# A change to a kernel

A Trainium2 kernel in Tile for eight cores. Each change is traced through the code before it is run; then its result is given, and at the end why.

## The inputs

From the reference program:

~~~python
kernel_name = 'mk_conv_preact_d4_conv_nchw2048_r4_1588b6'
~~~

The reference program's inputs, by name, type and shape, before any split over the cores:

~~~text
x: bfloat16 [4, 512, 16, 32]
L0_conv_gate_w: bfloat16 [8, 512]
L0_conv_w1: bfloat16 [8, 1024, 512]
L0_conv_w2: bfloat16 [8, 512, 1024]
L0_conv_w3: bfloat16 [8, 1024, 512]
L1_conv_w3: bfloat16 [512, 1, 3]
L1_conv_w7: bfloat16 [512, 1, 7]
L1_conv_w15: bfloat16 [512, 1, 15]
L1_conv_w_mix: bfloat16 [32, 96]
L2_conv_w3: bfloat16 [512, 1, 3]
L2_conv_w7: bfloat16 [512, 1, 7]
L2_conv_w15: bfloat16 [512, 1, 15]
L2_conv_w_mix: bfloat16 [32, 96]
L3_conv_w3: bfloat16 [512, 1, 3]
L3_conv_w7: bfloat16 [512, 1, 7]
L3_conv_w15: bfloat16 [512, 1, 15]
L3_conv_w_mix: bfloat16 [32, 96]
~~~

## The kernel

This version passes the check below.

~~~python
import contextlib
import numpy as np
import concourse.bass as bass
from concourse import mybir
from concourse.libnrt import PhysicalAddress, get_dma_mask_from_physical, logical_to_physical_core_id
BF = mybir.dt.bfloat16
F32 = mybir.dt.float32
I32 = mybir.dt.int32
U32 = mybir.dt.uint32
ALU = mybir.AluOpType
ACT = mybir.ActivationFunctionType
AX = mybir.AxisListType
GROUPS = [list(range(8))]
NT = 2048
D = 512
F = 1024
W = 96
TL = 32
HP = TL + 8 * W
TAPS = (3, 7, 15)
JB = (2, 3, 5)
JU = (6, 10, 18)
J4 = (8, 12, 20)
NN = 76
NH = 12
NTOK = 304
def input_shard_spec():
    return {}
def _consts():
    p = np.arange(128)
    cb = np.zeros((128, 512), np.float32)
    cb[:, 0:128] = np.eye(128)
    cb[:, 128:256] = (p[:, None] > p[None, :])
    cb[:, 256:384] = 1.0
    cb[:, 384:512] = p[None, :]
    cf = np.zeros((128, 136), np.float32)
    cf[:, 0:128] = (p[:, None] // 16 == p[None, :] // 16) / 16.0
    cf[:, 128:136] = np.arange(8)[None]
    return cb, cf
def kernel(tc, ins, outs, dbg=None):
    nc = tc.nc
    V, S, PE, GP, SY = nc.vector, nc.scalar, nc.tensor, nc.gpsimd, nc.sync
    xin = ins["x"][:, :, :, :].rearrange("b t h d -> (b t) (h d)")
    cbn, cfn = _consts()
    import ml_dtypes
    btab = nc.inline_tensor(cbn.astype(ml_dtypes.bfloat16), name="btab")
    ftab = nc.inline_tensor(cfn, name="ftab")
    hm = np.ones((8, 128, NN), np.float32)
    hm[0::2, :, 0:NH] = 0.0
    htab = nc.inline_tensor(hm.reshape(8, 128 * NN), name="htab")
    with contextlib.ExitStack() as es:
        cp = es.enter_context(tc.sbuf_pool(name="cp", bufs=1))
        wk = es.enter_context(tc.sbuf_pool(name="wk", bufs=2))
        ps = es.enter_context(tc.psum_pool(name="ps", bufs=2))
        pid_s = SY.partition_id()
        ET = mybir.EngineType
        es.enter_context(tc.manual_schedule(engines={ET.PE, ET.Activation, ET.DVE, ET.Pool, ET.SP}))
        def evac(eng, out, in_):
            (S.copy if eng == "S" else V.tensor_copy)(out=out, in_=in_)
        x_own = cp.tile([128, 3, D], BF, name="x_own")
        SY.dma_start(x_own[:, 1:3, :], xin[bass.ds(pid_s * 256, 256), :].rearrange("(b p) d -> p b d", p=128))
        perm = cp.tile([128, 128], BF, name="perm")
        cb = cp.tile([128, 512], BF, name="cb")
        S.dma_start(cb[:], btab[:, :])
        cf = cp.tile([128, 136], F32, name="cf")
        S.dma_start(cf[:], ftab[:, :])
        gate = cp.tile([8, D], BF, name="gate")
        SY.dma_start(gate[:], ins["L0_conv_gate_w"][:, :])
        ident, tri, ones, iot = (cb[:, 128 * i:128 * i + 128] for i in range(4))
        gsum = cf[:, 0:128]
        iota8 = cf[:, 128:136]
        junk = cp.tile([128, 512], BF, name="junk", tag="Sel")
        V.memset(junk[:], 0.0)
        mhalf = cp.tile([128, 4], F32, name="mhalf")
        V.memset(mhalf[:], -0.5)
        onesn = cp.tile([128, 128], BF, name="onesn")
        GP.memset(onesn[:], 1.0 / 8192.0)
        epst = cp.tile([128, 1], F32, name="epst")
        GP.memset(epst[:], 1e-5)
        actw = wk.tile([128, 1], F32, name="actw")
        S.activation(out=actw[:], in_=mhalf[:, 0:1], func=ACT.Silu)
        w1r = cp.tile([128, 8, D], BF, name="w1r", tag="rawA")
        w32r = cp.tile([128, 2, 4096], BF, name="w32r", tag="rawBC")
        w3r = w32r[:, 0].rearrange("p (b d) -> p b d", b=8)
        w2r = w32r[:, 1].rearrange("p (b f) -> p b f", b=4)
        SY.dma_start(w1r[:], ins["L0_conv_w1"][bass.ds(pid_s, 1), :, :].rearrange("o (b p) d -> p (o b) d", p=128))
        SY.dma_start(w3r, ins["L0_conv_w3"][bass.ds(pid_s, 1), :, :].rearrange("o (b p) d -> p (o b) d", p=128))
        SY.dma_start(x_own[:, 0, :], xin[bass.ds((pid_s * 256 + (NT - 128)) % NT, 128), :])
        wmix = cp.tile([32, 3, 96], BF, name="wmix")
        traw = cp.tile([128, 3, 100], BF, name="traw")
        ROFF = (0, 12, 40)
        SOFF = (0, 24, 64)
        for l in range(3):
            SY.dma_start(wmix[:, l, :], ins[f"L{l+1}_conv_w_mix"][:, :])
            for s, k in enumerate(TAPS):
                SY.dma_start(traw[:, l, ROFF[s]:ROFF[s] + 4 * k].rearrange("p (h k) -> p h k", k=k), ins[f"L{l+1}_conv_w{k}"][:, :, :].rearrange("(h p) o k -> p h (o k)", p=128))
        SY.dma_start(w2r, ins["L0_conv_w2"][bass.ds(pid_s, 1), :, :].rearrange("o (b p) f -> p (o b) f", p=128))
        hmask = cp.tile([128, NN], F32, name="hmask")
        SY.dma_start(hmask[:], htab[bass.ds(pid_s, 1), :].rearrange("o (p f) -> (o p) f", p=128))
        RP = cp.tile([128, 4, 3, 136], BF, name="RP")
        GP.memset(RP[:], 0.0)
        Ts = {}
        TAGS = {(1, 0): "w3T", (1, 1): "w2T", (2, 0): "xs0", (2, 1): "w1T", (2, 2): "rawBC"}
        def t_alloc(l, s):
            T = Ts[l, s] = cp.tile([128, 16, J4[s], 32], BF, name=f"T{l}{s}", tag=TAGS.get((l, s), f"T{l}{s}"))
            GP.memset(T[:, :, 0:2, :], 0.0)
        wup = ps.tile([128, 512], F32, name="wup", tag="Y")
        def warm(n, w=512):
            for _ in range(n):
                PE.matmul(wup[:, 0:w], lhsT=junk[:, 0:128], rhs=junk[:, 0:w], start=True, stop=True)
        for a in range(4):
            V.tensor_copy(out=perm[:, 32 * a:32 * a + 32], in_=cb[:, 32 * (3 - a):32 * (3 - a) + 32])
        warm(8)
        t_alloc(0, 2)
        t_alloc(0, 1)
        gT = cp.tile([128, 4, 8], BF, name="gT")
        sg = cp.tile([128, 8], F32, name="sg")
        mrn = cp.tile([128, 3, 3], F32, name="mrn")
        Mk = cp.tile([128, 3, 8], BF, name="Mk")
        Wg = cp.tile([128, 3, 8], F32, name="Wg")
        def gating(bs, first):
            n = len(bs)
            sl_ = slice(bs[0], bs[0] + n)
            def t(name, shape, dt=F32):
                return wk.tile([128, n] + shape, dt, name=f"{name}{n}", bufs=1)
            if first:
                gtp = ps.tile([128, 4, 8], BF, name="gtp", tag="sm")
                for c in range(4):
                    PE.transpose(gtp[:, c, :], gate[:, 128 * c:128 * c + 128], ident[0:8, 0:8])
            xtp = ps.tile([128, 8, 128], BF, name="xtp", tag="Y")
            for i, b in enumerate(bs):
                for c in range(4):
                    PE.transpose(xtp[:, i * 4 + c, :], x_own[:, b, 128 * c:128 * c + 128], ident)
            if first:
                S.copy(out=gT[:], in_=gtp[:])
                warm(3)
            xT = wk.tile([128, 8, 128], BF, name="xT", bufs=1)
            S.copy(out=xT[:, 0:4 * n, :], in_=xtp[:, 0:4 * n, :])
            st6 = t("st6", [6])
            mv = t("mv", [2])
            for i, b in enumerate(bs):
                V.bn_stats(out=st6[:, i, :], in_=x_own[:, b, :])
                V.bn_aggr(out=mv[:, i, :], in_=st6[:, i, :])
            me = t("me", [2])
            V.tensor_copy(out=me[:, :, 0], in_=mv[:, :, 0])
            V.tensor_tensor(out=me[:, :, 1], in0=mv[:, :, 0], in1=mv[:, :, 0], op=ALU.mult)
            V.tensor_tensor(out=me[:, :, 1], in0=me[:, :, 1], in1=mv[:, :, 1], op=ALU.add)
            yield
            gps = ps.tile([128, 2 * n], F32, name="gps", tag="sm")
            PE.matmul(gps[:], lhsT=gsum, rhs=me[:].rearrange("p b k -> p (b k)"), start=True, stop=True)
            gm = t("gm", [2])
            V.tensor_copy(out=gm[:].rearrange("p b k -> p (b k)"), in_=gps[:])
            var = t("var", [])
            V.tensor_tensor(out=var[:], in0=gm[:, :, 0], in1=gm[:, :, 0], op=ALU.mult)
            V.tensor_scalar(out=mrn[:, sl_, 0], in0=gm[:, :, 0], scalar1=-1.0, scalar2=None, op0=ALU.mult)
            V.scalar_tensor_tensor(out=var[:], in0=gm[:, :, 1], scalar=1e-5, in1=var[:], op0=ALU.add, op1=ALU.subtract)
            GP.tensor_tensor(out=mrn[:, sl_, 1], in0=var[:], in1=mhalf[:, 0:n], op=ALU.pow)
            lg = ps.tile([128, 3, 8], F32, name="lg", tag="sm")
            if first:
                for c in range(4):
                    PE.matmul(lg[:, 2, :], lhsT=ones, rhs=gT[:, c, :], start=(c == 0), stop=(c == 3))
                V.tensor_copy(out=sg[:], in_=lg[:, 2, :])
            for i in range(n):
                for c in range(4):
                    PE.matmul(lg[:, i, :], lhsT=xT[:, i * 4 + c, :], rhs=gT[:, c, :], start=(c == 0), stop=(c == 3))
            m8 = t("m8", [8])
            ix = t("ix", [8], U32)
            lc = t("lc", [8])
            for i, b in enumerate(bs):
                V.scalar_tensor_tensor(out=lc[:, i, :], in0=sg[:], scalar=mrn[:, b, 0:1], in1=lg[:, i, :], op0=ALU.mult, op1=ALU.add)
            for i, b in enumerate(bs):
                V.max(out=m8[:, i, :], in_=lc[:, i, :])
            for i, b in enumerate(bs):
                V.max_index(out=ix[:, i, :], in_max=m8[:, i, :], in_values=lc[:, i, :])
            yield
            ixf = t("ixf", [2])
            V.tensor_copy(out=ixf[:], in_=ix[:, :, 0:2])
            tk = t("tk", [2, 8])
            V.tensor_tensor(out=tk[:], in0=iota8.unsqueeze(1).unsqueeze(1).broadcast_to([128, n, 2, 8]), in1=ixf[:].unsqueeze(3).broadcast_to([128, n, 2, 8]), op=ALU.is_equal)
            V.tensor_tensor(out=Mk[:, sl_, :], in0=tk[:, :, 0, :], in1=tk[:, :, 1, :], op=ALU.add)
            yield
            V.tensor_tensor(out=mrn[:, sl_, 2], in0=mrn[:, sl_, 0], in1=mrn[:, sl_, 1], op=ALU.mult)
            yield
            dd = t("dd", [])
            V.tensor_tensor(out=dd[:], in0=m8[:, :, 0], in1=m8[:, :, 1], op=ALU.subtract)
            V.tensor_tensor(out=dd[:], in0=dd[:], in1=mrn[:, sl_, 1], op=ALU.mult)
            th = t("th", [])
            S.activation(out=th[:], in_=dd[:], func=ACT.Tanh, scale=0.5)
            yield
            gw = t("gw", [2])
            for k in range(2):
                V.tensor_scalar(out=gw[:, :, k], in0=th[:], scalar1=0.5 - k, scalar2=0.5, op0=ALU.mult, op1=ALU.add)
            V.tensor_tensor(out=tk[:], in0=tk[:], in1=gw[:].unsqueeze(3).broadcast_to([128, n, 2, 8]), op=ALU.mult)
            V.tensor_tensor(out=Wg[:, sl_, :], in0=tk[:, :, 0, :], in1=tk[:, :, 1, :], op=ALU.add)
            yield
        w1T = cp.tile([128, 4, F], BF, name="w1T", tag="w1T")
        w3T = cp.tile([128, 4, F], BF, name="w3T", tag="w3T")
        w2T = cp.tile([128, 8, D], BF, name="w2T", tag="w2T")
        def wtile(wr, c2):
            tp = ps.tile([128, 2, 1024], BF, name="tpw", tag="A")
            for c in range(2):
                for fb in range(8):
                    PE.transpose(tp[:, c, 128 * fb:128 * fb + 128], wr[:, fb, 128 * (2 * c2 + c):128 * (2 * c2 + c) + 128], ident)
            return tp
        def wevac(wT, c2, c, tp, eng):
            evac(eng, wT[:, 2 * c2 + c, :], tp[:, c, :])
        def w2piece(i, eng):
            tp = ps.tile([128, 1024], BF, name="tpw2", tag="Y")
            for f in range(2):
                for db in range(4):
                    PE.transpose(tp[:, 512 * f + 128 * db:512 * f + 128 * db + 128], w2r[:, db, 128 * (2 * i + f):128 * (2 * i + f) + 128], ident)
            evac(eng, w2T[:, 2 * i:2 * i + 2, :].rearrange("p f d -> p (f d)"), tp[:])
        G0 = gating([1, 2], True)
        next(G0)
        next(G0)
        tpa = wtile(w1r[:], 0)
        wevac(w1T, 0, 0, tpa, "S")
        wevac(w1T, 0, 1, tpa, "S")
        next(G0)
        SC = ps.tile([128, 3, 8], F32, name="SC", tag="sm")
        PE.matmul(SC[:, 1:3, :], lhsT=tri, rhs=Mk[:, 1:3, :], start=True, stop=False, skip_group_check=True)
        PE.matmul(SC[:, 1, :], lhsT=ones, rhs=Mk[:, 2, :], start=False, stop=True, skip_group_check=True)
        tpb = wtile(w1r[:], 1)
        warm(2)
        sla = wk.tile([128, 2, 8], F32, name="sla", bufs=1)
        V.tensor_scalar(out=sla[:], in0=Mk[:, 1:3, :], scalar1=1000.0, scalar2=float(W - 1 - 1000), op0=ALU.mult, op1=ALU.add)
        next(G0)
        xn0 = cp.tile([128, 2, D], BF, name="xn0")
        def norm0(b):
            V.tensor_scalar(out=xn0[:, b, :], in0=x_own[:, 1 + b, :], scalar1=mrn[:, 1 + b, 1:2], scalar2=mrn[:, 1 + b, 2:3], op0=ALU.mult, op1=ALU.add)
        norm0(0)
        sl2 = wk.tile([128, 16, 2], BF, name="sl2", bufs=1)
        V.tensor_tensor(out=sl2[:], in0=sla[:].rearrange("p b e -> p (b e)").unsqueeze(2).broadcast_to([128, 16, 2]), in1=SC[:, 1:3, :].rearrange("p b e -> p (b e)").unsqueeze(2).broadcast_to([128, 16, 2]), op=ALU.subtract)
        P = cp.tile([128, 2, 8, W], BF, name="P", tag="P")
        for b in range(2):
            V.tensor_tensor(out=P[:, b].rearrange("p e (x y) -> p e x y", y=2),
                            in0=iot[:, 0:W].rearrange("p (x y) -> p x y", y=2).unsqueeze(1).broadcast_to([128, 8, W // 2, 2]),
                            in1=sl2[:, 8 * b:8 * b + 8, :].unsqueeze(2).broadcast_to([128, 8, W // 2, 2]), op=ALU.is_equal)
            if b == 0:
                norm0(1)
        xs = [cp.tile([128, 8, 2, W], BF, name=f"xs{z}", tag=f"xs{z}") for z in range(2)]
        xr = [cp.tile([128, 8, 2, W], BF, name=f"xr{z}", tag=f"xr{z}") for z in range(2)]
        with tc.collective(replica_groups=GROUPS, shared_outs=[xr[0][:], xr[1][:]], sems=2) as cc:
            incs = []
            for z in range(2):
                for ci in range(2):
                    c = 2 * z + ci
                    if ci:
                        dpa = ps.tile([128, 2, 512], F32, name="dpa", tag="A")
                    for eh in range(2):
                        if ci:
                            dpf = dpa[:, eh, 0:4 * W]
                        else:
                            dpf = ps.tile([128, 4 * W], F32, name="dp", tag="Y")[:]
                        for b in range(2):
                            PE.matmul(dpf, lhsT=xn0[:, b, 128 * c:128 * c + 128], rhs=P[:, b, 4 * eh:4 * eh + 4, :].rearrange("p e w -> p (e w)"), start=(b == 0), stop=(b == 1))
                        evac("SV"[eh], xs[z][:, 4 * eh:4 * eh + 4, ci, :], dpf.rearrange("p (e w) -> p e w", w=W))
                incs.append(cc.remote_dma_broadcast_einops(xr[z][:].rearrange("p s c w -> p s (c w)"), xs[z][:].rearrange("p s c w -> p s (c w)"), remote_sem=cc.sems[z], rearrange="R P S F -> S P R F"))
            for z in range(2):
                cc.wait_inc(cc.sems[z], incs[z], acquire=[xr[z][:]])
        for b in range(4):
            for s, K in enumerate(TAPS):
                GP.tensor_copy(out=RP[:, b, :, SOFF[s]:SOFF[s] + 4 * JU[s]].rearrange("p l (h u) -> p l h u", u=JU[s])[:, :, :, b:b + K],
                               in_=traw[:, :, ROFF[s]:ROFF[s] + 4 * K].rearrange("p l (h k) -> p l h k", k=K))
        wevac(w1T, 1, 0, tpb, "S")
        wevac(w1T, 1, 1, tpb, "V")
        for c2 in range(2):
            tpc = wtile(w3r, c2)
            wevac(w3T, c2, 0, tpc, "S")
            wevac(w3T, c2, 1, tpc, "V")
        G1 = gating([0], False)
        next(G1)
        wsel = cp.tile([128, 4, 408, 2], BF, name="wsel")
        def taps(h4):
            tp = ps.tile([128, 512], F32, name="tapp", tag="Y")
            for b in range(4):
                PE.matmul(tp[32 * b:32 * b + 32, 0:408], lhsT=ident[:, 32 * h4:32 * h4 + 32], rhs=RP[:, b].rearrange("p l n -> p (l n)"), start=True, stop=True, skip_group_check=True)
            S.copy(out=wsel[:, h4], in_=tp[:, 0:408].unsqueeze(2).broadcast_to([128, 408, 2]))
        wmT = cp.tile([128, 3, 3, 32], BF, name="wmT")
        mp = ps.tile([128, 9, 32], F32, name="mp", tag="sm")
        for i in range(9):
            for b in range(4):
                PE.matmul(mp[32 * b:32 * b + 32, i, :], lhsT=wmix[:, i // 3, 32 * (i % 3):32 * (i % 3) + 32], rhs=ident[0:32, 0:32], start=(i == 0), stop=(i == 8), skip_group_check=True)
        S.copy(out=wmT[:].rearrange("p l i c -> p (l i) c"), in_=mp[:])
        rel = cp.tile([128, 3, 8], F32, name="rel")
        yr2 = cp.tile([128, 2, 8, 256], BF, name="yr2", tag="rawA")
        yr = [yr2[:, z] for z in range(2)]
        ys = cp.tile([128, 2, 8, 256], BF, name="ys", tag="w1T")
        Sel = cp.tile([128, 8, 4, NN], BF, name="Sel", tag="Sel")
        sTb = {1: cp.tile([128, 8, 128], BF, name="sT1", tag="P"), 2: cp.tile([128, 8, 128], BF, name="sT2", tag="xs1"), 0: cp.tile([128, 8, 128], BF, name="sT0")}
        def sel_build(b, e4):
            for e in range(e4 * 4, e4 * 4 + 4):
                V.tensor_scalar(out=sTb[b][:, e, :], in0=iot, scalar1=rel[:, b, e:e + 1], scalar2=Wg[:, b, e:e + 1], op0=ALU.is_equal, op1=ALU.mult)
        def sel_piece(b, e4, eng):
            tp = ps.tile([128, 4, 128], BF, name="tp", tag="Y")
            for k in range(4):
                PE.transpose(tp[:, k, :], sTb[b][:, e4 * 4 + k, :], ident)
            n0, n1, t0 = (0, NH, 80) if b == 0 else (NH + 32 * (b - 1), NH + 32 * b, 0)
            evac(eng, Sel[:, e4 * 4:e4 * 4 + 4, :, n0:n1], tp[:, :, t0:].rearrange("p e (n a) -> p e a n", a=4))
        t_alloc(0, 0)
        t_alloc(1, 2)
        cch = tc.collective(replica_groups=GROUPS, shared_outs=[yr2[:]], sems=2)
        ccy = cch.__enter__()
        def t_chunks(l, eng, s):
            if (l, s) not in Ts:
                t_alloc(l, s)
            T = Ts[l, s]
            for h in range(16):
                r = (16 * s + h) % 3
                o0 = l * 136 + SOFF[s] + (h // 4) * JU[s]
                eng.tensor_tensor(out=T[:, h, 2:, :].rearrange("p u (x y) -> p u x y", y=2),
                                  in0=wsel[:, h % 4, o0:o0 + JU[s], :].unsqueeze(2).broadcast_to([128, JU[s], 16, 2]),
                                  in1=wmT[:, l, r, :].rearrange("p (x y) -> p x y", y=2).unsqueeze(1).broadcast_to([128, JU[s], 16, 2]), op=ALU.mult)
                yield 0.05 + 0.0176 * JU[s]
        def all_chunks(lst):
            for l, s in lst:
                yield from t_chunks(l, V, s)
        chunks = all_chunks([(0, 2), (0, 1), (0, 0), (1, 2)])
        def fill(us):
            while us > 0:
                c = next(chunks, None)
                if c is None:
                    return
                us -= c
        hT = cp.tile([128, 8, HP], BF, name="hT", tag="hT")
        GP.memset(hT[:, :, 0:TL], 0.0)
        HC = 4 * W
        SB = [(1, 0), (1, 1), (2, 0), (2, 1), (0, 0), (0, 1)]
        def extra(i):
            if i == 0:
                next(G1)
            if i == 1:
                next(G1)
            if i == 2:
                next(G1)
                PE.matmul(SC[:, 0, :], lhsT=tri, rhs=Mk[:, 0, :], start=True, stop=True, skip_group_check=True)
                next(G0)
                next(G1)
            if i == 3:
                for b0, b1, k in ((0, 1, TL - 1), (1, 3, TL + W - 1)):
                    V.tensor_scalar(out=rel[:, b0:b1, :], in0=SC[:, b0:b1, :], scalar1=-1.0, scalar2=float(k), op0=ALU.mult, op1=ALU.add)
                next(G0)
            if i == 4:
                next(G1)
            if i < 4:
                taps(i)
            if 4 <= i < 8:
                w2piece(i - 4, "SV"[i % 2])
            if 7 <= i < 13:
                sel_build(*SB[i - 7])
            if i == 4:
                list(t_chunks(2, GP, 0))
            if i == 8:
                list(t_chunks(2, GP, 2))
            if i in (5, 6, 7):
                fill(0.3)
            if i >= 13:
                fill(0.7)
        for f in range(8):
            for hh in range(2):
                pp = ps.tile([128, 2, 512], F32, name="pp", tag="A")
                for i, wT in enumerate((w1T, w3T)):
                    for c in range(4):
                        PE.matmul(pp[:, i, 0:HC].rearrange("p (s w) -> p s w", w=W), lhsT=wT[:, c, 128 * f:128 * f + 128], rhs=xr[c // 2][:, 4 * hh:4 * hh + 4, c % 2, :], start=(c == 0), stop=(c == 3))
                sl = wk.tile([128, HC], BF, name="sl", bufs=3)
                S.activation(out=sl[:], in_=pp[:, 0, 0:HC], func=ACT.Silu)
                V.tensor_tensor(out=hT[:, f, TL + hh * HC:TL + hh * HC + HC], in0=sl[:], in1=pp[:, 1, 0:HC], op=ALU.mult)
                extra(2 * f + hh)
        if True:
            cc = ccy
            incs = []
            for z in range(2):
                for d2 in range(4):
                    yp = ps.tile([128, 2, 256], F32, name="yp", tag="Y")
                    for k in range(2):
                        d = 2 * d2 + k
                        for f in range(8):
                            PE.matmul(yp[:, k, :], lhsT=hT[:, f, W * d:W * d + 128], rhs=w2T[:, f, 256 * z:256 * z + 256], start=(f == 0), stop=(f == 7))
                    evac("S", ys[:, z, 2 * d2:2 * d2 + 2, :], yp[:])
                    fill(1.6)
                incs.append(cc.remote_dma_broadcast_einops(yr[z], ys[:, z], remote_sem=cc.sems[z], rearrange="R P S F -> S P R F"))
            for z in range(2):
                cc.wait_inc(cc.sems[z], incs[z], acquire=[yr[z]])
        cch.__exit__(None, None, None)
        for i in range(6):
            sel_piece(*SB[i], "SV"[i % 2])
        fill(99)
        list(t_chunks(1, GP, 1))
        list(t_chunks(1, GP, 0))
        list(t_chunks(2, GP, 1))
        S.activation(out=actw[:], in_=hT[:, 7, 0:1], func=ACT.Sqrt, scale=0.0)
        cv5 = cp.tile([128, 5, 16, NN], BF, name="cv5", tag="hT")
        xb = cp.tile([128, 16, NN], BF, name="xb0", tag="P")
        sq = cv5[:, 4]
        stp = ps.tile([128, 2, NN], F32, name="stp", tag="sm")
        def square(xb, h0, h1, n0):
            S.activation(out=sq[:, h0:h1, n0:], in_=xb[:, h0:h1, n0:], func=ACT.Square)
        def stats(stp, xb, h0, h1, n0, first, last):
            for h in range(h0, h1):
                PE.matmul(stp[:, 0, n0:], lhsT=onesn[:], rhs=xb[:, h, n0:], start=(first and h == h0), stop=False, skip_group_check=True)
            for h in range(h0, h1):
                PE.matmul(stp[:, 1, n0:], lhsT=onesn[:], rhs=sq[:, h, n0:], start=False, stop=(last and h == h1 - 1), skip_group_check=True)
        identp = ident.rearrange("p (n a) -> p a n", a=4)
        cpts = []
        for z in range(2):
            cpt = ps.tile([128, 2, 512], F32, name="cpt", tag="A")
            cpts.append(cpt[:, :, 0:NTOK].rearrange("p c (a n) -> p c a n", a=4))
            for ci in range(2):
                cc_ = slice(128 * (2 * z + ci), 128 * (2 * z + ci) + 128)
                PE.matmul(cpts[z][:, ci, :, 0:NH], lhsT=x_own[:, 0, cc_], rhs=identp[:, :, 20:32], start=True, stop=False, skip_group_check=True)
                for b in range(2):
                    PE.matmul(cpts[z][:, ci, :, NH + 32 * b:NH + 32 * b + 32], lhsT=x_own[:, 1 + b, cc_], rhs=identp, start=False, stop=False, skip_group_check=True)
        xnat = cp.tile([128, 4, 4, NN], BF, name="xnat", tag="xr1")
        sqn = sq.rearrange("p (c a) n -> p c a n", a=4)
        for z in range(2):
            for ci in range(2):
                for e in range(8):
                    PE.matmul(cpts[z][:, ci].rearrange("p a n -> p (a n)"), lhsT=yr[z][:, e, 128 * ci:128 * ci + 128], rhs=Sel[:, e].rearrange("p a n -> p (a n)"), start=False, stop=(e == 7), skip_group_check=True)
                evac("SV"[ci], xnat[:, 2 * z + ci], cpts[z][:, ci])
            S.activation(out=sqn[:, 2 * z:2 * z + 2], in_=xnat[:, 2 * z:2 * z + 2], func=ACT.Square)
            for a in range(4):
                for hh in range(4):
                    q = 3 - a
                    evac("V", xb[32 * q:32 * q + 32, 8 * z + hh:8 * z + 8:4, :], xnat[32 * hh:32 * hh + 32, 2 * z:2 * z + 2, a, :])
        for z in range(2):
            for k, src in ((0, xnat), (1, sqn)):
                for ci in range(2):
                    for a in range(4):
                        PE.matmul(stp[:, k, :], lhsT=onesn[:], rhs=src[:, 2 * z + ci, a, :], start=(z + k + ci + a == 0), stop=(z + k + ci + a == 6), skip_group_check=True)
        if dbg is not None:
            SY.dma_start(dbg["x1"][:, :], xb[:].rearrange("p h n -> p (h n)"))
        for l in range(3):
            n0 = 4 * l
            nw = NN - n0
            ng = 19 - l
            red = wk.tile([128, 2, 19], F32, name="red")
            V.tensor_reduce(out=red[:, :, l:], in_=stp[:, :, n0:].rearrange("p k (g f) -> p k g f", f=4), axis=AX.X, op=ALU.add)
            m2 = wk.tile([128, 19], F32, name="m2")
            V.tensor_tensor(out=m2[:, l:], in0=red[:, 0, l:], in1=red[:, 0, l:], op=ALU.mult)
            vv = wk.tile([128, 19], F32, name="vv")
            V.tensor_tensor(out=vv[:, l:], in0=red[:, 1, l:], in1=m2[:, l:], op=ALU.subtract)
            rn = wk.tile([128, 19], F32, name="rn")
            S.activation(out=vv[:, l:], in_=vv[:, l:], func=ACT.Sqrt, bias=epst[:])
            V.reciprocal(out=rn[:, l:], in_=vv[:, l:])
            re = wk.tile([128, 2, 19, 4], BF, name="re")
            V.tensor_tensor(out=re[:, 0, l:, :], in0=hmask[:].rearrange("p (g f) -> p g f", f=4)[:, l:, :], in1=rn[:, l:].unsqueeze(2).broadcast_to([128, ng, 4]), op=ALU.mult)
            V.scalar_tensor_tensor(out=re[:, 1, l:, :], in0=red[:, 0, l:].unsqueeze(2).broadcast_to([128, ng, 4]), scalar=-1.0, in1=re[:, 0, l:, :], op0=ALU.mult, op1=ALU.mult)
            ref = re[:].rearrange("p k g f -> p k (g f)")
            xn = cv5[:, 2 + l % 2]
            for g2 in range(2):
                for k, op in ((0, ALU.mult), (1, ALU.add)):
                    for g in (2 * g2, 2 * g2 + 1):
                        hs = slice(4 * g, 4 * g + 4)
                        V.tensor_tensor(out=xn[:, hs, n0:], in0=(xn if k else xb)[:, hs, n0:], in1=ref[:, k, n0:].unsqueeze(1).broadcast_to([128, 4, nw]), op=op)
            n1 = n0 + 4
            if l < 2:
                xb2 = cv5[:, l]
                stp = ps.tile([128, 2, NN], F32, name="stp", tag="sm")
            else:
                xb2 = cp.tile([128, 16, NN], BF, name="xb3", tag="xr0")[:]
                of = outs[0][:, :, :, :].rearrange("b t h d -> (b t) (h d)").rearrange("(s n a) c -> n s a c", s=8, a=4)
                fo2 = cp.tile([64, 2, 4, 8, 32], BF, name="fo2", tag="Sel")
                fin0 = cp.tile([64, 8, 1024], BF, name="fin0", tag="T01")
                fin1 = cp.tile([64, 8, 1024], BF, name="fin1", tag="w3T")
                fin = [fin0, fin1]
                cco = es.enter_context(tc.collective(replica_groups=GROUPS, shared_outs=[fin0[:], fin1[:]], sems=2))
                def to_tokens(h0, nh, eng):
                    tp = ps.tile([64, 4, 128], F32, name="tpo", tag="Y")
                    for k in range(nh):
                        PE.matmul(tp[:, k, :], lhsT=xb2[:, h0 + k, NH:], rhs=perm[:], start=(k == 0), stop=(k == nh - 1), skip_group_check=True)
                    evac(eng, fo2[:, h0 // 8, :, h0 % 8:h0 % 8 + nh, :], tp[:, 0:nh].rearrange("p h (a d) -> p a h d", a=4))
                def send(z):
                    for arm in tc.SwitchCoreId([ET.Pool], n=256):
                        me = arm.logical % 8
                        phys = [logical_to_physical_core_id(arm.logical - me + r, arm.node_id_4) for r in range(8)]
                        masks = [get_dma_mask_from_physical(p, phys[0]) for p in phys]
                        to = PhysicalAddress.from_phys(phys[0], node_id=arm.node_id_4)
                        if me:
                            cco.remote_dma(fin[z][:, me, :], fo2[:, z].rearrange("p a h d -> p (a h d)"), remote_sem=cco.sems[z], pid=to.pnc, routing_id=to.rid, dma_engine_mask=masks[me])
                        else:
                            cco.wait_entry_barrier(synchronizes=[fin[z][:, 1:, :]])
                            cco.wait_inc(cco.sems[z], sum(bin(m).count("1") for m in masks[1:]), acquire=[fin[z][:, 1:, :]])
            for g in range(4):
                if g % 2 == 0:
                    cv = ps.tile([128, 2, 512], F32, name="cv", tag="A")
                cvg = cv[:, g % 2, 0:4 * NN].rearrange("p (h n) -> p h n", n=NN)
                first = True
                for hh in range(4):
                    if l == 2 and g >= 2 and hh == 1:
                        for h0 in ((0, 4), (8,))[g - 2]:
                            to_tokens(h0, 4, "S")
                        if g == 2:
                            send(0)
                    h = 4 * g + hh
                    o = cvg[:, hh, n1:]
                    for i3 in range(3):
                        i_ = 3 * h + i3
                        s, hs = i_ // 16, i_ % 16
                        J = JB[s]
                        Th = Ts[l, s][:, hs, :, :].rearrange("p u d -> p (u d)")
                        for j in range(J):
                            jj = J - 1 - j
                            rhs = xn[:, hs, n1 - j:NN - j]
                            PE.matmul(o, lhsT=Th[:, 128 * jj:128 * jj + 128], rhs=rhs, start=first, stop=(hh == 3 and i3 == 2 and jj == 0), skip_group_check=True)
                            first = False
                V.tensor_tensor(out=xb2[:, 4 * g:4 * g + 4, n1:], in0=cvg[:, :, n1:], in1=xb[:, 4 * g:4 * g + 4, n1:], op=ALU.add)
                if l == 2 and g == 3:
                    to_tokens(12, 2, "S")
                    to_tokens(14, 2, "V")
                    send(1)
                if l < 2:
                    square(xb2, 4 * g, 4 * g + 4, n1)
                    if g:
                        stats(stp, xb2, 4 * g - 4, 4 * g, n1, g == 1, False)
                    if g == 3:
                        stats(stp, xb2, 12, 16, n1, False, True)
            xb = xb2
            if dbg is not None:
                GP.memset(xb2[:, :, 0:n1], 0.0)
                SY.dma_start(dbg[f"x{l+2}"][:, :], xb2.rearrange("p h n -> p (h n)"))
        for z in range(2):
            with tc.If(pid_s == 0):
                SY.dma_start(of[:, 0, :, 256 * z:256 * z + 256], fo2[:, z].rearrange("p a h d -> p a (h d)"))
                for a in range(4):
                    SY.dma_start(of[:, 1:, a, 256 * z:256 * z + 256], fin[z][:, 1:, 256 * a:256 * a + 256])
~~~

## The check

Each version is built for the chip and then run in the instruction-level simulator with its race detector on. The run must end, and the outputs must be finite and agree with the reference within bounds. A version can fail by a data race, a semaphore race, a deadlock, NaN or inf, wrong values, a read of memory that it has not written, or a refusal by the build. The simulator fills memory that was never written with NaN and refuses most reads of bytes that still belong to an earlier tile. Tile gives a tile its slot at its first write; tiles of one tag take their slots in the order in which the code first writes them, while other ready work may be reordered; a deadlock over slots is found when the kernel is built.

## Change 1, to the kernel above

~~~diff
--- before.py
+++ after.py
@@ -33,7 +33,8 @@
     cb[:, 128:256] = (p[:, None] > p[None, :])
     cb[:, 256:384] = 1.0
     cb[:, 384:512] = p[None, :]
-    cf = np.zeros((128, 136), np.float32)
+    cf = np.zeros((128, 137), np.float32)
+    cf[80:, 136] = 1.0
     cf[:, 0:128] = (p[:, None] // 16 == p[None, :] // 16) / 16.0
     cf[:, 128:136] = np.arange(8)[None]
     return cb, cf
@@ -62,7 +63,7 @@
         perm = cp.tile([128, 128], BF, name="perm")
         cb = cp.tile([128, 512], BF, name="cb")
         S.dma_start(cb[:], btab[:, :])
-        cf = cp.tile([128, 136], F32, name="cf")
+        cf = cp.tile([128, 137], F32, name="cf")
         S.dma_start(cf[:], ftab[:, :])
         gate = cp.tile([8, D], BF, name="gate")
         SY.dma_start(gate[:], ins["L0_conv_gate_w"][:, :])
@@ -283,6 +284,8 @@
                 PE.matmul(mp[32 * b:32 * b + 32, i, :], lhsT=wmix[:, i // 3, 32 * (i % 3):32 * (i % 3) + 32], rhs=ident[0:32, 0:32], start=(i == 0), stop=(i == 8), skip_group_check=True)
         S.copy(out=wmT[:].rearrange("p l i c -> p (l i) c"), in_=mp[:])
         rel = cp.tile([128, 3, 8], F32, name="rel")
+        lred = cp.tile([128, 1], F32, name="lred")
+        full = cp.tile([128, 1], I32, name="full")
         yr2 = cp.tile([128, 2, 8, 256], BF, name="yr2", tag="rawA")
         yr = [yr2[:, z] for z in range(2)]
         ys = cp.tile([128, 2, 8, 256], BF, name="ys", tag="w1T")
@@ -333,6 +336,7 @@
                 next(G1)
             if i == 2:
                 next(G1)
+                V.tensor_scalar(out=Mk[:, 0, :], in0=Mk[:, 0, :], scalar1=cf[:, 136:137], scalar2=None, op0=ALU.mult)
                 PE.matmul(SC[:, 0, :], lhsT=tri, rhs=Mk[:, 0, :], start=True, stop=True, skip_group_check=True)
                 next(G0)
                 next(G1)
@@ -342,6 +346,14 @@
                 next(G0)
             if i == 4:
                 next(G1)
+                late = wk.tile([128, 3, 8], BF, name="late", bufs=1)
+                V.tensor_scalar(out=late[:, 0, :], in0=rel[:, 0, :], scalar1=0.0, scalar2=None, op0=ALU.is_lt)
+                V.tensor_scalar(out=late[:, 1:3, :], in0=rel[:, 1:3, :], scalar1=float(TL), scalar2=None, op0=ALU.is_lt)
+                V.tensor_tensor(out=late[:], in0=late[:], in1=Mk[:], op=ALU.mult)
+                lsum = ps.tile([128, 24], F32, name="lsum", tag="sm")
+                PE.matmul(lsum[:], lhsT=ones, rhs=late[:].rearrange("p b e -> p (b e)"), start=True, stop=True)
+                V.tensor_reduce(out=lred[:], in_=lsum[:], axis=AX.X, op=ALU.add)
+                V.tensor_copy(out=full[:], in_=lred[:])
             if i < 4:
                 taps(i)
             if 4 <= i < 8:
@@ -384,6 +396,46 @@
         cch.__exit__(None, None, None)
         for i in range(6):
             sel_piece(*SB[i], "SV"[i % 2])
+        over = nc.values_load(full[0:1, 0:1], engines=(ET.PE, ET.Activation, ET.DVE, ET.SP), min_val=0, max_val=1 << 20)
+        xd = cp.tile([128, 4, 384], BF, name="xd", tag="w3T")
+        acc = cp.tile([128, 3, D], F32, name="acc", tag="w2T")
+        fb = cp.tile([128, 12, 512], BF, name="fb", tag="hT")
+        with tc.If(over < (1<<20)):
+            for b in range(3):
+                V.tensor_scalar(out=fb[:, 0, :], in0=x_own[:, b, :], scalar1=mrn[:, b, 1:2], scalar2=mrn[:, b, 2:3], op0=ALU.mult, op1=ALU.add)
+                tp = ps.tile([128, 4, 128], BF, name="tpd", tag="Y")
+                for c in range(4):
+                    PE.transpose(tp[:, c, :], fb[:, 0, 128 * c:128 * c + 128], ident)
+                S.copy(out=xd[:, :, 128 * b:128 * b + 128], in_=tp[:])
+                V.tensor_copy(out=acc[:, b, :], in_=x_own[:, b, :])
+            for e in range(8):
+                ya = ps.tile([128, 2, 512], F32, name="ya", tag="A")
+                yb = ps.tile([128, 512], F32, name="yb", tag="sm")
+                pp = ps.tile([128, 2, 512], F32, name="ppd", tag="A")
+                for f in range(8):
+                    raw = fb[:, 3 * (f % 2):3 * (f % 2) + 3, :]
+                    wt = fb[:, 6:9, :]
+                    fs = slice(128 * f, 128 * f + 128)
+                    SY.dma_start(raw[:, 0, :], ins["L0_conv_w1"][e, fs, :])
+                    SY.dma_start(raw[:, 1, :], ins["L0_conv_w3"][e, fs, :])
+                    SY.dma_start(raw[:, 2, :].rearrange("p (b f) -> p b f", b=4), ins["L0_conv_w2"][e, :, fs].rearrange("(b p) f -> p b f", p=128))
+                    for k in range(3):
+                        tp = ps.tile([128, 4, 128], BF, name="tpd", tag="Y")
+                        for c in range(4):
+                            PE.transpose(tp[:, c, :], raw[:, k, 128 * c:128 * c + 128], ident)
+                        evac("SVS"[k], wt[:, k, :], tp[:].rearrange("p c f -> p (c f)"))
+                    for k in range(2):
+                        for c in range(4):
+                            PE.matmul(pp[:, k, 0:384], lhsT=wt[:, k, 128 * c:128 * c + 128], rhs=xd[:, c, :], start=(c == 0), stop=(c == 3))
+                    S.activation(out=fb[:, 9, 0:384], in_=pp[:, 0, 0:384], func=ACT.Silu)
+                    V.tensor_tensor(out=fb[:, 10, 0:384], in0=fb[:, 9, 0:384], in1=pp[:, 1, 0:384], op=ALU.mult)
+                    for b in range(3):
+                        PE.matmul(yb[:] if b == 2 else ya[:, b, :], lhsT=fb[:, 10, 128 * b:128 * b + 128], rhs=wt[:, 2, :], start=(f == 0), stop=(f == 7), skip_group_check=True)
+                for b in range(3):
+                    V.scalar_tensor_tensor(out=acc[:, b, :], in0=yb[:] if b == 2 else ya[:, b, :], scalar=Wg[:, b, e:e + 1], in1=acc[:, b, :], op0=ALU.mult, op1=ALU.add)
+            for b in range(3):
+                V.tensor_copy(out=x_own[:, b, :], in_=acc[:, b, :])
+            V.memset(Sel[:], 0.0)
         fill(99)
         list(t_chunks(1, GP, 1))
         list(t_chunks(1, GP, 0))
~~~

### Trace

1. The hunks in order.
 - `cf` and `ftab` grow from 136 to 137 F32 columns; column 136 is 1 for partitions 80 and up.
 - `lred` (F32) and `full` (I32), both [128,1], join `cp`.
 - `extra(2)` masks `Mk[:, 0, :]` on Vector before the `SC[:, 0, :]` matmul.
 - `extra(4)` adds `late` (`wk`), `lsum` (PSUM tag `sm`), a reduce and an integer copy.
 - After the `sel_piece` loop: `values_load` on PE, ACT, DVE and SP; tiles `xd` (tag `w3T`), `acc` (tag `w2T`), `fb` (tag `hT`); then an If holding a dense evaluation over PSUM tags `Y`, `A`, `sm`, writing `x_own` and clearing `Sel`.

2. Constants. `iota8 = cf[:, 128:136]` and `gsum = cf[:, 0:128]` keep their columns, and the DMA takes `ftab[:, :]` whole, so both sides are [128,137]. Nothing shifts.

3. Does the mask meet a written `Mk[:, 0]`, and does it spoil a rank? G1 runs to its first yield before the loop, to its second at i=0, and to its third at i=1, where `Mk[:, sl_, :]` is written. The mask at i=2 follows on Vector. `tri` is `p[:, None] > p[None, :]`, so output m sums tokens after m. For m ≥ 80 every token counted lies at 80 or above and keeps its 1. `Sel` uses `t0 = 80` for block 0, so only those ranks are used. Correct.

4. The overflow count. `rel` is written at i=3 and `late` reads it at i=4. For blocks 1 and 2, `rel = 127 - SC`, and `rel < 32` means SC > 95, which matches W = 96. For block 0, `rel = 31 - SC < 0` means SC > 31, matching TL. `lsum` is 24 F32 columns, below one 2 KiB bank. `full` receives the reduction with a dtype change on Vector, which has integer conversion.

5. PSUM space. `A` holds 2 slots of 2 banks, `Y` 2 of 1, `sm` 2 of 1: 8 banks, all in use. `lsum` needs an `sm` slot at i=4. `SC` was read last at i=3 and the second `lg` at i=0, so slots are free. No new tag appears.

6. The branch. `over < (1<<20)` holds for any possible count (at most 24 columns of 128), so the body always runs. `x_own` becomes x plus the gated expert sum, and `Sel` becomes zero, so the later combine adds nothing to it. The body is therefore meant to give the right answer.

7. Dense arithmetic, first trip e=0, f=0. `raw[:, 0]` is 128 rows f by 512 d; each transposed chunk c is [d, f]. `lhsT=wt[:, k, 128c..]` with `rhs=xd[:, c, :]` gives [f, 384 tokens], 1536 B, inside one bank. `raw[:, 2]` holds four d blocks by 128 f; transposed it becomes [f, 512 d]. `lhsT=fb[:, 10, 128b..]` gives [tokens, 512]. `ya` has one bank per block and `yb` a third, so each `start=(f == 0)` clears only its own bank, as the Trainium skill's PSUM page on the 2 KiB zero region requires. Middle trip f=4 accumulates in those banks; f=7 stops, and the Vector step multiplies by `Wg[:, b, e:e+1]`. The arithmetic agrees.

8. PSUM slots in the loop. Per e, `ppd` is written first and `ya` next, filling both `A` slots; both are released by the last readers of that e, before e+1 writes. `tpd` rotates in `Y`. There is no cycle here.

9. SBUF tag `w3T`: its tile is last read in the expert loop, before the If. `xd` takes 3072 B of an 8192 B slot, and `T(1,0)` is first written after the If. Tag `w2T`: its last reads are the `yp` matmuls, before the If; `acc` takes 6144 B, and `T(1,1)` comes after. Both hand over in order.

10. Tag `hT`, in `cp` with `bufs=1`. `hT` is 8 × 800 × 2 = 12800 B; `fb` is 12 × 512 × 2 = 12288 B, so the size fits. Is every access of `hT` before the first write of `fb`? The `yp` matmuls are. But below the If, untouched by the diff, stands `S.activation(out=actw[:], in_=hT[:, 7, 0:1], func=ACT.Sqrt, scale=0.0)`. It reads `hT` after the whole dense body in code order. In the old kernel the next tile of this tag was `cv5`, whose first write follows that line.

11. Follow it. The slot of `hT` is released when all its accessors are done, this activation included. The first write of `fb` is `V.tensor_scalar(out=fb[:, 0, :], ...)` at b=0 inside the If, and it needs that one slot. Can the activation move ahead? `manual_schedule` names `ET.Activation`, so ACT keeps the written order, and the If is scheduled as one unit. ACT must first finish the body's `S.copy(out=xd[...], in_=tp[:])`, which needs the PE transposes of `fb[:, 0]`, which need the Vector write. That write waits for the slot, the slot for the activation, and the activation for the body. The cycle closes.

12. Remaining places. `V.memset(Sel[:], 0.0)` follows the `sel_piece` evacuations on the dependency record and precedes the combine matmuls. No Pool instruction is in the body, so leaving Pool out of `values_load` costs nothing. `fin1` and `cv5` are later tiles of their tags and add no early reader.

13. Weighing. The masking, the count and the dense arithmetic hold. The late `hT` read behind `fb` is certain on every schedule, since one slot has to serve both tiles in contradictory order. The expected result is a slot deadlock found when the kernel is built, before any value is computed.

Verdict before the run: it deadlocks (chance of passing: 4 in 100).

### Result

The version deadlocked.

~~~text
concourse.bass_interp.DeadlockException: Deadlock detected!
Tile fb_1095 (needed by I-1096, BassTileConditionalBlock from kernel.py::403) is waiting for a slot of tag 'hT' of pool 'cp' (bufs=1); all of that tag's slots are held by hT_457.
If the tiles on a line above must be live at the same time, raise bufs= for their tag or give some of them another tag.
Core 0, ins I-3349, InstTensorTensor from kernel.py::314 deadlocked waiting for instruction I-1096, BassTileConditionalBlock from kernel.py::403 to start in instruction I-3349
Core 0, ins I-3351, InstMemset from kernel.py::107 deadlocked waiting for instruction I-1104, InstTensorCopy from kernel.py::410 to start in instruction I-3351
Core 0, ins I-3352, InstTensorTensor from kernel.py::314 deadlocked waiting for instruction I-3351, InstMemset from kernel.py::107 to start in instruction I-3352
Core 0, ins I-3352, InstTensorTensor from kernel.py::314 deadlocked waiting for instruction I-1104, InstTensorCopy from kernel.py::410 to start in instruction I-3352
Core 0, ins I-3353, InstTensorTensor from kernel.py::314 deadlocked waiting for instruction I-3352, InstTensorTensor from kernel.py::314 to start in instruction I-3353
Core 0, ins I-3353, InstTensorTensor from kernel.py::314 deadlocked waiting for instruction I-1104, InstTensorCopy from kernel.py::410 to start in instruction I-3353
Core 0, ins I-3354, InstTensorTensor from kernel.py::314 deadlocked waiting for instruction I-3353, InstTensorTensor from kernel.py::314 to start in instruction I-3354
Core 0, ins I-3355, InstTensorTensor from kernels/kernel.p
~~~

## Trying a fix

Steps 10 and 11 found this fault: the message has `fb_1095` of conditional block I-1096 waiting for tag `hT` of pool `cp` (bufs=1), held by `hT_457`. A repair must remove the `actw` read of `hT` behind the If; `epst` serves, since `scale=0.0` discards the finite input.

~~~diff
--- before.py
+++ after.py
@@ -441,5 +441,5 @@
         list(t_chunks(1, GP, 0))
         list(t_chunks(2, GP, 1))
-        S.activation(out=actw[:], in_=hT[:, 7, 0:1], func=ACT.Sqrt, scale=0.0)
+        S.activation(out=actw[:], in_=epst[:, 0:1], func=ACT.Sqrt, scale=0.0)
         cv5 = cp.tile([128, 5, 16, NN], BF, name="cv5", tag="hT")
         xb = cp.tile([128, 16, NN], BF, name="xb0", tag="P")
~~~

The last readers of `hT` become the `yp` matmuls, all written before the If, so its slot can pass to `fb` and later to `cv5`. `epst` is written once and stays live for the later bias reads, so no slot or space is added. The remaining risk is what the deadlock hid: the register load and branch on `over`, and the dense values, neither of which has yet run. Those traced as sound. Chance of passing: 82 in 100.

The patched version passed the check.

The run confirms that the change of one operand clears the deadlock, and that the load of `over`, the branch and the dense body, which it had hidden, pass the check; the patched version was not run on a chip. The patch cures the fault for the check and keeps every line of change 1. The outputs do not test the values of the mask and the count: the body runs for any possible count, clears `Sel`, and weighs by `Wg`, which does not depend on `Mk`. The word "must" in the try is too strict: moving the activation above the If, or giving `fb` another tag with room for it, would also break the cycle; neither was run.

## Why change 1 failed

A slot is released only after every accessor of its tile, and with `bufs=1` the next tile of the tag cannot be written before that. The rule comes from Tile's release of tiles. In the passing kernel the next tile of the tag was `cv5`, and its first write comes after the activation, so the same line was harmless there. In change 1 the next tile is `fb`, written inside the If, while the activation that still reads `hT` stands behind the If in the fixed order of its engine: each waits for the other.

On a chip. The build stops while the instructions are being ordered, so no program exists and nothing reaches a chip.

The trace in hindsight. The forecast was right, and by the real cause. Steps 10 and 11 decided it.

Step 12 holds: the printed body has instructions on Vector, Activation, PE and SP only, and the patched version keeps the same `values_load` without Pool.

Step 9 is false in "an 8192 B slot": `fin1` also has tag `w3T` and takes 8 × 1024 × 2 = 16384 B per partition, and a slot is as large as the largest tile of its tag. `xd` fits either way, so the conclusion of the step stands. The counts that bear on the verdict hold: 8 × 800 × 2 = 12800 B, 12 × 512 × 2 = 12288 B, and 8 PSUM banks.

The patched version keeps the dense body, the mask and the count and passes. That bears out the dense arithmetic and the slots of steps 5 to 9 for the check. For the mask and the count of steps 3 and 4 it shows only that they build and run without a race; that their values are right rests on the trace.

To carry over. When a new tile takes the tag of an old one in a pool with `bufs=1`, look for every access of the old tile, read or write, below the new tile's first write, table-warming activations that use it as a dummy input included.
